# A change to a kernel

A Trainium2 kernel in Tile for eight cores. Each change is traced through the code before it is run; then its result is given, and at the end why.

## The reference

~~~python
import numpy as np
import jax
import jax.numpy as jnp
def _softmax(x, axis=-1):
    return jax.nn.softmax(x, axis=axis)
def _gelu(x):
    return jax.nn.gelu(x, approximate=True)
def _silu(x):
    return jax.nn.silu(x)
def _sigmoid(x):
    return jax.nn.sigmoid(x)
def _layernorm(x, axis=-1, eps=1e-05):
    m = jnp.mean(x, axis=axis, keepdims=True)
    v = jnp.var(x, axis=axis, keepdims=True)
    return (x - m) / jnp.sqrt(v + eps)
def _scatter_add(tgt, idx, src, axis=0):
    return tgt.at[idx].add(src)
def _segment_sum(src, seg, n):
    return jax.ops.segment_sum(src, seg, n)
kernel_name = 'mk_adj_preln_d1_adj_r2_12b02e'
def setup_float32(seed: int=0):
    np.random.seed(seed)
    _w = jnp.asarray
    def _rec_inputs():
        import jax
        import jax.numpy as jnp
        _gk = jax.random.key(0)
        x = 7.22e-05 + 1 * jax.random.normal(jax.random.fold_in(_gk, 1), (8, 1024, 256), jnp.float32)
        _w = (1.0 + jnp.arange(1024, dtype=jnp.float32)) ** (-0.5)
        _w = _w / _w.mean()
        _pij = jnp.clip(0.00390625 * _w[:, None] * _w[None, :], 0.0, 1.0)
        _a = jax.random.uniform(jax.random.fold_in(_gk, 2), (8, 1024, 1024)) < _pij
        _a = jnp.logical_or(_a, jnp.swapaxes(_a, -1, -2))
        _a = jnp.logical_or(_a, jnp.eye(1024, dtype=bool))
        _af = _a.astype(jnp.float32)
        _af = _af * jax.random.uniform(jax.random.fold_in(_gk, 3), (8, 1024, 1024), jnp.float32, 0.05, 1)
        adj = _af
        return (x, adj)
    x, adj = _rec_inputs()
    def _L0_gnn_setup():
        import jax, jax.numpy as jnp
        import numpy as np
        EPS_LN = 1e-05
        def hypergraph_conv(x, adj, W, b):
            N, C, _ = adj.shape
            H = (adj != 0).astype(x.dtype)
            w = adj.reshape(N, -1)[:, :C]
            xw = jnp.einsum('ncd,hd->nch', x, W)
            Dn = jnp.einsum('nce,ne->nc', H, w)
            Dn = jnp.where(Dn > 0, 1.0 / Dn, 0.0)
            Be = H.sum(axis=1)
            Be = jnp.where(Be > 0, 1.0 / Be, 0.0)
            m = Be[:, :, None] * jnp.einsum('nce,nch->neh', H, xw)
            out = Dn[:, :, None] * jnp.einsum('nce,neh->nch', H, m)
            return out + b
        def layer_norm(x, g, b):
            mu = jnp.mean(x, axis=-1, keepdims=True)
            var = jnp.var(x, axis=-1, keepdims=True)
            return (x - mu) * jax.lax.rsqrt(var + EPS_LN) * g + b
        key = jax.random.key(0)
        ks = jax.random.split(key, 4)
        N, C, Din, Dh, Dout = (16, 512, 256, 512, 256)
        x = jax.random.normal(ks[0], (N, C, Din), dtype=jnp.float32)
        adj = jax.random.uniform(ks[1], (N, C, C), dtype=jnp.float32, minval=0.1, maxval=1.0)
        W1 = jax.random.normal(ks[2], (Dh, Din), dtype=jnp.float32) * (1.0 / np.sqrt(Din))
        b1 = jnp.zeros((Dh,), dtype=jnp.float32)
        gamma = jnp.ones((Dh,), dtype=jnp.float32)
        beta = jnp.zeros((Dh,), dtype=jnp.float32)
        W2 = jax.random.normal(ks[3], (Dout, Dh), dtype=jnp.float32) * (1.0 / np.sqrt(Dh))
        b2 = jnp.zeros((Dout,), dtype=jnp.float32)
        return {'x': x, 'adj': adj, 'W1': W1, 'b1': b1, 'gamma': gamma, 'beta': beta, 'W2': W2, 'b2': b2}
    _L0_gnn_all = _L0_gnn_setup()
    _L0_gnn_in = {k: v for k, v in _L0_gnn_all.items() if k in ('W1', 'b1', 'gamma', 'beta', 'W2', 'b2')}
    del _L0_gnn_all
    return {'x': x, 'adj': adj, 'L0_gnn_W1': _L0_gnn_in['W1'], 'L0_gnn_b1': _L0_gnn_in['b1'], 'L0_gnn_gamma': _L0_gnn_in['gamma'], 'L0_gnn_beta': _L0_gnn_in['beta'], 'L0_gnn_W2': _L0_gnn_in['W2'], 'L0_gnn_b2': _L0_gnn_in['b2']}
def reference_float32(x, adj, L0_gnn_W1, L0_gnn_b1, L0_gnn_gamma, L0_gnn_beta, L0_gnn_W2, L0_gnn_b2):
    import jax
    import jax.numpy as jnp
    def _L0_gnn_ref(x, adj, W1, b1, gamma, beta, W2, b2):
        import jax, jax.numpy as jnp
        import numpy as np
        EPS_LN = 1e-05
        def hypergraph_conv(x, adj, W, b):
            N, C, _ = adj.shape
            H = (adj != 0).astype(x.dtype)
            w = adj.reshape(N, -1)[:, :C]
            xw = jnp.einsum('ncd,hd->nch', x, W)
            Dn = jnp.einsum('nce,ne->nc', H, w)
            Dn = jnp.where(Dn > 0, 1.0 / Dn, 0.0)
            Be = H.sum(axis=1)
            Be = jnp.where(Be > 0, 1.0 / Be, 0.0)
            m = Be[:, :, None] * jnp.einsum('nce,nch->neh', H, xw)
            out = Dn[:, :, None] * jnp.einsum('nce,neh->nch', H, m)
            return out + b
        def layer_norm(x, g, b):
            mu = jnp.mean(x, axis=-1, keepdims=True)
            var = jnp.var(x, axis=-1, keepdims=True)
            return (x - mu) * jax.lax.rsqrt(var + EPS_LN) * g + b
        h = jax.nn.relu(hypergraph_conv(x, adj, W1, b1))
        h = layer_norm(h, gamma, beta)
        y = hypergraph_conv(h, adj, W2, b2)
        return y + x
    h = jnp.maximum(_layernorm(x, axis=-1), 0.0)
    x = x + _L0_gnn_ref(h, adj, L0_gnn_W1, L0_gnn_b1, L0_gnn_gamma, L0_gnn_beta, L0_gnn_W2, L0_gnn_b2)
    return x
_drawn_inputs = setup_float32
def setup_float32(seed=0):
    import zlib
    import numpy as np
    out = dict(_drawn_inputs(seed))
    spreads = {'L0_gnn_b1': (0.0, 0.1),
     'L0_gnn_gamma': (1.0, 0.2),
     'L0_gnn_beta': (0.0, 0.1),
     'L0_gnn_b2': (0.0, 0.8)}
    factors = {}
    for name, (base, spread) in spreads.items():
        noise = np.random.default_rng([zlib.crc32(name.encode()), seed]).standard_normal(out[name].shape)
        drawn = base * np.exp(spread * noise) if base else spread * noise
        out[name] = jnp.asarray(drawn.astype(out[name].dtype))
    for name, factor in factors.items():
        out[name] = (out[name] * factor).astype(out[name].dtype)
    return out
def setup_inputs():
    return {k: jnp.asarray(v).astype(jnp.bfloat16) for k, v in setup_float32(0).items()}
def reference(**inputs):
    out = reference_float32(**{k: v.astype(jnp.float32) for k, v in inputs.items()})
    return jax.tree.map(lambda v: v.astype(jnp.bfloat16), out)
~~~

## The kernel

This version passes the check below.

~~~python
from concourse import bass, mybir
import concourse.tile as tile
from concourse.masks import make_identity
from concourse.libnrt import get_dma_mask_from_physical, logical_to_physical_core_id, PhysicalAddress
F32 = mybir.dt.float32
BF16 = mybir.dt.bfloat16
I32 = mybir.dt.int32
ACT = mybir.ActivationFunctionType
OP = mybir.AluOpType
ENG = mybir.EngineType
MESH = ("core_a", "core_b", "hbm")
P = 128
KB = 8
D = 256
HID = 512
EPS = 1e-5
TINY = 1.1754944e-38
def input_shard_spec():
    return {"x": (MESH, None, None), "adj": (MESH, None, None)}
def kernel(tc, ins, outs):
    nc = tc.nc
    x, adj = ins["x"], ins["adj"]
    W1, b1 = ins["L0_gnn_W1"], ins["L0_gnn_b1"]
    gamma, beta = ins["L0_gnn_gamma"], ins["L0_gnn_beta"]
    W2, b2 = ins["L0_gnn_W2"], ins["L0_gnn_b2"]
    out = outs[0]
    out_v = out.rearrange("r (k p) d -> p r k d", p=P)
    pe, dve, act, pool = nc.tensor, nc.vector, nc.scalar, nc.gpsimd
    with (
        tc.sbuf_pool(name="sb", bufs=1) as sb,
        tc.sbuf_pool(name="wk", bufs=3) as wk,
        tc.psum_pool(name="ps", bufs=1) as ps,
    ):
        every = [sb.tile([P, 8, D], BF16, name=f"every{k}") for k in range(KB)]
        y = [sb.tile([P, D], BF16, name=f"y{k}") for k in range(KB)]
        x_sb = sb.tile([P, KB, D], BF16, name="x_sb")
        adj_sb = sb.tile([P, KB, 1024], BF16, name="adj_sb")
        x_v = x[0].rearrange("(k p) d -> p k d", p=P)
        adj_v = adj[0].rearrange("(k p) e -> p k e", p=P)
        b1_sb = sb.tile([4, P], BF16, name="b1_sb")
        gamma_b = sb.tile([P, HID], BF16, name="gamma_b")
        w2_sb = sb.tile([P, 2, HID], BF16, name="w2_sb")
        wrow = sb.tile([P, 1024], BF16, name="wrow")
        vrow = sb.tile([1, 2 * HID + D], BF16, name="vrow")
        h0c = sb.tile([P, D], F32, name="h0c")
        beta_b = sb.tile([P, HID], BF16, name="beta_b")
        b2_b = sb.tile([P, D], BF16, name="b2_b")
        ident = sb.tile([P, P], BF16, name="ident")
        ones = sb.tile([P, 1], BF16, name="ones")
        epsc = sb.tile([P, 1], F32, name="epsc")
        junkw = sb.tile([P, 512], BF16, name="junkw")
        h_sb = sb.tile([P, KB, D + 8], BF16, name="h_sb")
        mv = sb.tile([P, KB, 2], F32, name="mv")
        rs = sb.tile([P, KB], F32, name="rs")
        nmr = sb.tile([P, KB], F32, name="nmr")
        H = sb.tile([P, KB, 1024], BF16, name="H")
        HT = sb.tile([P, KB, 1024], BF16, name="HT")
        deg = sb.tile([P, KB], F32, name="deg")
        Be = sb.tile([P, KB], F32, name="Be")
        m1 = sb.tile([P, KB, D], BF16, name="m1")
        Ds = sb.tile([P, KB], F32, name="Ds")
        Dr = sb.tile([P, KB], F32, name="Dr")
        Dn = sb.tile([P, KB], F32, name="Dn")
        Dnh = sb.tile([P, KB], BF16, name="Dnh")
        Dnb = sb.tile([P, 1024], F32, name="Dnb")
        dprod = sb.tile([P, KB, 1024], BF16, name="dprod")
        wmean = sb.tile([P, 2], F32, name="wmean")
        vec = sb.tile([P, 4], F32, name="vec")
        w1t = sb.tile([P, 2, HID], BF16, name="w1t")
        fold = sb.tile([P, 512], F32, name="fold")
        w2g = sb.tile([P, 2, HID], BF16, name="w2g")
        w2n = sb.tile([P, 2, HID], BF16, name="w2n")
        wsum = sb.tile([P, 2], F32, name="wsum")
        w2c = sb.tile([P, 4, D + 16], BF16, name="w2c")
        vcol = sb.tile([P, 2], F32, name="vcol")
        v_dram = tc.dram_tile([D], F32, name="v_dram")
        v_b = sb.tile([P, D], F32, name="v_b")
        base = sb.tile([P, KB, D], F32, name="base")
        xb = sb.tile([P, KB, D], F32, name="xb")
        tT = sb.tile([P, 2, 1024], BF16, name="tT")
        rT = sb.tile([P, 4, 1024], BF16, name="rT")
        r2T = sb.tile([P, 4, 1024], BF16, name="r2T")
        xw2 = sb.tile([P, KB, D], BF16, name="xw2")
        mom = sb.tile([P, KB, 2], F32, name="mom")
        var = sb.tile([P, KB], F32, name="var")
        rstd = sb.tile([P, KB], F32, name="rstd")
        m2 = sb.tile([P, KB, D], BF16, name="m2")
        Hb = lambda k, e: H[:, k, e * P : (e + 1) * P]
        b1c = lambda hb: vec[:, hb : hb + 1]
        def acc(shape, name, dt=F32):
            return ps.tile(shape, dt, name=name, tag="acc", bufs=7)
        def side(shape, name, dt=F32):
            return ps.tile(shape, dt, name=name, tag="side", bufs=1)
        def load(eng, t, src):
            eng.dma_start(out=t, in_=src)
        def bn(k):
            st = wk.tile([P, 6], F32, name="bst")
            dve.bn_stats(st[:], x_sb[:, k, :])
            return st
        def aggr(k, st):
            dve.bn_aggr(mv[:, k, :], st[:])
        def ln_root(lo, hi):
            act.activation(rs[:, lo:hi], mv[:, lo:hi, 1], ACT.Abs_reciprocal_sqrt, bias=epsc[:])
            pool.tensor_scalar(nmr[:, lo:hi], mv[:, lo:hi, 0], -1.0, None, OP.mult)
        def ln_coef(lo, hi):
            pool.tensor_tensor(nmr[:, lo:hi], nmr[:, lo:hi], rs[:, lo:hi], OP.mult)
        def norm_act(k):
            act.activation(h_sb[:, k, 0:D], x_sb[:, k, :], ACT.Relu, bias=nmr[:, k : k + 1], scale=rs[:, k : k + 1])
        def compare(k):
            dve.tensor_scalar(H[:, k, :], adj_sb[:, k, :], 0.0, None, OP.not_equal)
        def transpose_load(g):
            c, e = g // 2 * 512, g % 2 * 4
            nc.sync.dma_start_transpose(out=HT[:, e : e + 4, c : c + 512], in_=adj[0, c : c + 512, e * P : (e + 4) * P])
        def transpose_compare(g, i=None):
            c = g // 2 * 512
            for e in [g % 2 * 4 + 2 * j for j in range(2) if i is None or i == j]:
                dve.tensor_scalar(HT[:, e : e + 2, c : c + 512], HT[:, e : e + 2, c : c + 512], 0.0, None, OP.not_equal)
        sps = {}
        def s_row(k):
            for e in range(KB):
                if k == 0:
                    sps[e] = (side if e == KB - 1 else acc)([P, D + 1], "sp")
                pe.matmul(sps[e][:], lhsT=Hb(k, e), rhs=h_sb[:, k, 0 : D + 1], start=k == 0, stop=k == KB - 1)
        def s_out(es):
            for e in es:
                dve.tensor_scalar(deg[:, e : e + 1], sps[e][:, D : D + 1], 1.0, None, OP.max)
            for e in es:
                dve.reciprocal(Be[:, e : e + 1], deg[:, e : e + 1])
            for e in es:
                act.activation(m1[:, e, :], sps[e][:, 0:D], ACT.Copy, scale=Be[:, e : e + 1])
        def d_row(k):
            dve.scalar_tensor_tensor(dprod[:, k, :], H[:, k, :], 1.0, wrow[:], OP.mult, OP.mult, accum_out=Ds[:, k : k + 1])
        def d_prod(eng, k):
            eng.tensor_tensor(dprod[:, k, :], H[:, k, :], wrow[:], OP.mult)
        def d_fold(k):
            pool.tensor_tensor(fold[:], dprod[:, k, 0:512], dprod[:, k, 512:1024], OP.add)
            pool.tensor_tensor(fold[:, 0:D], fold[:, 0:D], fold[:, D : 2 * D], OP.add)
        def d_sum(k):
            act.activation(dprod[:, k, :], dprod[:, k, :], ACT.Copy, accum_out=Ds[:, k : k + 1])
        def dn(ch):
            ks = slice(ch * 4, ch * 4 + 4)
            dve.tensor_scalar(Dr[:, ks], Ds[:, ks], TINY, None, OP.max)
            dve.reciprocal(Dr[:, ks], Dr[:, ks])
            dve.scalar_tensor_tensor(Dn[:, ks], Ds[:, ks], 0.0, Dr[:, ks], OP.is_gt, OP.mult)
            dve.tensor_copy(Dnh[:, ks], Dn[:, ks])
        tps = {}
        def t_mm(ch, db, lo, hi):
            if lo == 0:
                tps[ch, db] = acc([P, 512], "tps")
            for e in range(lo, hi):
                pe.matmul(tps[ch, db][:], lhsT=m1[:, e, db * P : (db + 1) * P], rhs=HT[:, e, ch * 512 : (ch + 1) * 512], start=e == 0, stop=e == KB - 1)
        def t_out(ch, db):
            cs = slice(ch * 512, (ch + 1) * 512)
            dve.tensor_tensor(tT[:, db, cs], tps[ch, db][:], Dnb[:, cs], OP.mult)
        def dn_row(ch):
            dps = side([P, 512], "dps")
            for j in range(4):
                k = ch * 4 + j
                pe.matmul(dps[:, j * P : (j + 1) * P], lhsT=Dnh[:, k : k + 1].to_broadcast([P, P]), rhs=ident[:], start=j == 0, stop=j == 3)
            act.copy(Dnb[:, ch * 512 : (ch + 1) * 512], dps[:])
        def r_group(ch, hb):
            cs = slice(ch * 512, (ch + 1) * 512)
            rps = acc([P, 512], "rps")
            for db in range(2):
                pe.matmul(rps[:], lhsT=w1t[:, db, hb * P : (hb + 1) * P], rhs=tT[:, db, cs], start=db == 0, stop=db == 1)
            act.activation(rT[:, hb, cs], rps[:], ACT.Relu, bias=b1c(hb))
            dve.tensor_tensor(r2T[:, hb, cs], rT[:, hb, cs], rT[:, hb, cs], OP.mult)
        xps = {}
        def xw2_mm(k):
            xps[k] = (side if k == 7 else acc)([P, D + 2], "xps")
            for hb in range(4):
                pe.matmul(xps[k][:, 0 : D + 1], lhsT=rT[:, hb, k * P : (k + 1) * P], rhs=w2c[:, hb, 0 : D + 1], start=hb == 0, stop=False)
        def r2_sum(ch):
            cs = slice(ch * 512, (ch + 1) * 512)
            dve.tensor_tensor(r2T[:, 0:2, cs], r2T[:, 0:2, cs], r2T[:, 2:4, cs], OP.add)
            dve.tensor_tensor(r2T[:, 0, cs], r2T[:, 0, cs], r2T[:, 1, cs], OP.add)
        def xw2_ssq(k):
            pe.matmul(xps[k][:, D + 1 : D + 2], lhsT=r2T[:, 0, k * P : (k + 1) * P], rhs=ones[:], start=False, stop=True)
            dve.tensor_copy(mom[:, k, :], xps[k][:, D : D + 2])
        def norms(ch):
            ks = slice(ch * 4, ch * 4 + 4)
            dve.tensor_tensor(var[:, ks], mom[:, ks, 0], mom[:, ks, 0], OP.mult)
            dve.tensor_tensor(var[:, ks], mom[:, ks, 1], var[:, ks], OP.subtract)
            dve.tensor_scalar(var[:, ks], var[:, ks], 0.0, None, OP.max)
            act.activation(rstd[:, ks], var[:, ks], ACT.Abs_reciprocal_sqrt, bias=epsc[:])
        def xw2_out(k):
            if k % 2 == 0:
                act.activation(xw2[:, k, :], xps[k][:, 0:D], ACT.Copy, scale=rstd[:, k : k + 1])
            else:
                dve.tensor_scalar(xw2[:, k, :], xps[k][:, 0:D], rstd[:, k : k + 1], None, OP.mult)
        mps = {}
        def m_mm(e, lo, hi):
            if lo == 0:
                mps[e] = acc([P, D], "mps")
            for k in range(lo, hi):
                pe.matmul(mps[e][:], lhsT=Hb(k, e), rhs=xw2[:, k, :], start=k == 0, stop=k == KB - 1)
        def m_out(e):
            dve.scalar_tensor_tensor(m2[:, e, :], mps[e][:], Be[:, e : e + 1], v_b[:], OP.mult, OP.add)
        with tc.manual_schedule(engines={ENG.SP, ENG.PE, ENG.DVE, ENG.Activation, ENG.Pool}):
            row = lambda v: v.rearrange("(o d) -> o d", o=1)
            load(nc.sync, x_sb[:, 0:2, :], x_v[:, 0:2, :])
            xl = lambda k: load(nc.sync, x_sb[:, k : k + 2, :], x_v[:, k : k + 2, :])
            al = lambda k: load(nc.sync, adj_sb[:, k, :], adj_v[:, k, :])
            al(0)
            xl(2)
            al(1)
            xl(4)
            al(2)
            al(3)
            al(4)
            xl(6)
            load(nc.sync, vrow[:, 0:HID], row(gamma))
            for k in range(5, KB):
                al(k)
            load(nc.sync, b1_sb[:], b1.rearrange("(a p) -> a p", p=P))
            load(nc.sync, vrow[:, HID : 2 * HID], row(beta))
            load(nc.sync, vrow[:, 2 * HID :], row(b2))
            for g in range(3):
                transpose_load(g)
            load(nc.sync, w2_sb[:], W2.rearrange("(a p) d -> p a d", p=P))
            transpose_load(3)
            nc.sync.dma_start_transpose(out=w1t[:], in_=W1[:, :])
            dve.memset(junkw[:], 0.0)
            dve.memset(epsc[:], EPS)
            act.activation(rstd[:, 0:1], epsc[:], ACT.Abs_reciprocal_sqrt, bias=epsc[:])
            make_identity(nc, ident[:])
            pool.memset(h_sb[:, :, D : D + 1], 1.0)
            pool.memset(ones[:], 1.0 / HID)
            pool.memset(w2c[:, :, D : D + 1], 1.0 / HID)
            def warm(n):
                wps = side([P, 512], "wps")
                for i in range(n):
                    pe.matmul(wps[:], lhsT=junkw[:, 0:P], rhs=junkw[:], start=True, stop=True)
            warm(8)
            def ln(lo, hi):
                st = [bn(k) for k in range(lo, hi)]
                for k in range(lo, hi):
                    aggr(k, st[k - lo])
                ln_root(lo, hi)
                ln_coef(lo, hi)
            aggr(0, bn(0))
            act.activation(rs[:, 0:1], mv[:, 0:1, 1], ACT.Abs_reciprocal_sqrt, bias=epsc[:])
            dve.tensor_scalar(h0c[:], x_sb[:, 0, :], mv[:, 0, 0:1], None, OP.subtract)
            compare(0)
            act.activation(h_sb[:, 0, 0:D], h0c[:], ACT.Relu, scale=rs[:, 0:1])
            pool.partition_broadcast(wrow[:], adj_sb[0:1, 0, :])
            s_row(0)
            ln(1, 3)
            compare(1)
            norm_act(1)
            s_row(1)
            norm_act(2)
            ln(3, 5)
            compare(2)
            s_row(2)
            norm_act(3)
            norm_act(4)
            ln(5, 6)
            compare(3)
            s_row(3)
            norm_act(5)
            pool.partition_broadcast(gamma_b[:], vrow[:, 0:HID])
            compare(4)
            s_row(4)
            ln(6, 8)
            compare(5)
            s_row(5)
            norm_act(6)
            norm_act(7)
            compare(6)
            s_row(6)
            d_prod(dve, 0)
            d_sum(0)
            compare(7)
            s_row(7)
            for k in range(4, KB):
                d_prod(pool, k)
            d_fold(7)
            d_prod(dve, 1)
            s_out((0, 1))
            s_out((2, 3))
            transpose_compare(0, 0)
            transpose_compare(0, 1)
            s_out((4, 5))
            s_out((6, 7))
            d_row(2)
            d_sum(1)
            d_sum(4)
            transpose_compare(1)
            d_row(3)
            d_sum(5)
            transpose_compare(2)
            dn(0)
            for a in range(2):
                dve.scalar_tensor_tensor(w2g[:, a, :], w2_sb[:, a, :], 1.0, gamma_b[:], OP.mult, OP.mult, accum_out=wsum[:, a : a + 1])
            dve.tensor_scalar(wmean[:], wsum[:], 1.0 / HID, None, OP.mult)
            transpose_compare(3)
            t_mm(0, 0, 0, 4)
            t_mm(0, 1, 0, 4)
            t_mm(0, 0, 4, 8)
            t_mm(0, 1, 4, 8)
            t_mm(1, 0, 0, 4)
            dn_row(0)
            t_mm(1, 1, 0, 4)
            vps = acc([P, 4], "vps", BF16)
            pe.transpose(vps[:], b1_sb[:], ident[0:4, 0:4])
            t_out(0, 0)
            t_out(0, 1)
            d_sum(6)
            act.activation(fold[:, 0:D], fold[:, 0:D], ACT.Copy, accum_out=Ds[:, 7:8])
            act.copy(vec[:], vps[:])
            dn(1)
            for a in range(2):
                dve.tensor_scalar(w2n[:, a, :], w2g[:, a, :], wmean[:, a : a + 1], None, OP.subtract)
                nc.sync.dma_start_transpose(out=w2c[:, :, a * P : (a + 1) * P], in_=w2n[:, a, :])
            t_mm(1, 0, 4, 8)
            t_mm(1, 1, 4, 8)
            pool.partition_broadcast(beta_b[:], vrow[:, HID : 2 * HID])
            pool.partition_broadcast(b2_b[:], vrow[:, 2 * HID :])
            vprod = []
            for a in range(2):
                t = sb.tile([P, HID], F32, name=f"vprod{a}")
                pool.tensor_tensor(t[:], w2_sb[:, a, :], beta_b[:], OP.mult)
                vprod.append(t)
            pool.tensor_tensor(xb[:], x_sb[:], b2_b[:].unsqueeze(1).to_broadcast([P, KB, D]), OP.add)
            pool.tensor_tensor(base[:], xb[:], h_sb[:, :, 0:D], OP.add)
            r_group(0, 0)
            r_group(0, 1)
            dn_row(1)
            t_out(1, 0)
            t_out(1, 1)
            r_group(0, 2)
            r_group(0, 3)
            r2_sum(0)
            for hb in range(4):
                r_group(1, hb)
            r2_sum(1)
            for a in range(2):
                act.activation(vprod[a][:], vprod[a][:], ACT.Copy, accum_out=vcol[:, a : a + 1])
            nc.sync.dma_start(out=v_dram[:].rearrange("(a p) -> p a", p=P), in_=vcol[:])
            nc.sync.dma_start(out=v_b[:], in_=row(v_dram).to_broadcast([P, D]))
            for ch in range(2):
                for k in range(ch * 4, ch * 4 + 4):
                    xw2_mm(k)
                for k in range(ch * 4, ch * 4 + 4):
                    xw2_ssq(k)
                norms(ch)
                for k in range(ch * 4, ch * 4 + 4):
                    xw2_out(k)
            for e in range(4):
                m_mm(e, 0, 4)
            for e in range(4):
                m_mm(e, 4, 8)
                m_out(e)
            for e in range(4, KB):
                m_mm(e, 0, KB)
                m_out(e)
            for k in range(KB):
                yps = acc([P, D], "yps")
                for e in range(KB):
                    pe.matmul(yps[:], lhsT=HT[:, e, k * P : (k + 1) * P], rhs=m2[:, e, :], start=e == 0, stop=e == KB - 1)
                dve.scalar_tensor_tensor(y[k][:], yps[:], Dn[:, k : k + 1], base[:, k, :], OP.mult, OP.add)
        with tc.collective(replica_groups=[list(range(8))], shared_outs=[t[:] for t in every], sems=KB) as cc:
            for arm in tc.SwitchCoreId([ENG.Pool, ENG.SP], n=256):
                rank = arm.logical % 8
                src = int(arm) % 128
                dst = logical_to_physical_core_id(arm.logical - rank, arm.node_id_4, trn_type="TRN2")
                if rank == 0:
                    cc.wait_entry_barrier(synchronizes=[t[:] for t in every])
                    inc = 0
                    for r in range(1, 8):
                        other = logical_to_physical_core_id(arm.logical + r, arm.node_id_4, trn_type="TRN2")
                        inc += get_dma_mask_from_physical(other, dst).bit_count()
                    for k in range(2):
                        nc.sync.dma_start(out=out_v[:, 0, k, :], in_=y[k][:])
                    for k in range(KB):
                        if k >= 2:
                            nc.sync.dma_start(out=out_v[:, 0, k, :], in_=y[k][:])
                        cc.wait_inc(cc.sems[k], inc, acquire=[every[k][:]])
                        nc.sync.dma_start(out=out_v[:, 1:8, k, :], in_=every[k][:, 1:8, :])
                else:
                    pa = PhysicalAddress.from_phys(dst, node_id=arm.node_id_4)
                    mask = get_dma_mask_from_physical(src, dst)
                    for k in range(KB):
                        cc.remote_dma(
                            every[k][:, rank, :], y[k][:], remote_sem=cc.sems[k],
                            pid=pa.pnc, routing_id=pa.rid, dma_engine_mask=mask,
                        )
~~~

## The check

Each version is built for the chip and then run in the instruction-level simulator with its race detector on. The run must end, and the outputs must be finite and agree with the reference within bounds. A version can fail by a data race, a semaphore race, a deadlock, NaN or inf, wrong values, a read of memory that it has not written, or a refusal by the build. The simulator fills memory that was never written with NaN and refuses most reads of bytes that still belong to an earlier tile. Tile gives a tile its slot at its first write; tiles of one tag take their slots in the order in which the code first writes them, while other ready work may be reordered; a deadlock over slots is found when the kernel is built.

## Change 1, to the kernel above

~~~diff
--- before.py
+++ after.py
@@ -41,7 +41,7 @@
         gamma_b = sb.tile([P, HID], BF16, name="gamma_b")
         w2_sb = sb.tile([P, 2, HID], BF16, name="w2_sb")
         wrow = sb.tile([P, 1024], BF16, name="wrow")
-        vrow = sb.tile([1, 2 * HID + D], BF16, name="vrow")
+        seed = sb.tile([P, 1024 + HID], BF16, name="seed")
         h0c = sb.tile([P, D], F32, name="h0c")
         beta_b = sb.tile([P, HID], BF16, name="beta_b")
         b2_b = sb.tile([P, D], BF16, name="b2_b")
@@ -108,6 +108,8 @@
             act.activation(h_sb[:, k, 0:D], x_sb[:, k, :], ACT.Relu, bias=nmr[:, k : k + 1], scale=rs[:, k : k + 1])
         def compare(k):
             dve.tensor_scalar(H[:, k, :], adj_sb[:, k, :], 0.0, None, OP.not_equal)
+        def spread(t, lo, hi):
+            dve.stream_shuffle(t[:].bitcast(F32), seed[:, lo:hi].bitcast(F32), [0] * 32)
         def transpose_load(g):
             c, e = g // 2 * 512, g % 2 * 4
             nc.sync.dma_start_transpose(out=HT[:, e : e + 4, c : c + 512], in_=adj[0, c : c + 512, e * P : (e + 4) * P])
@@ -209,21 +211,24 @@
             al(3)
             al(4)
             xl(6)
-            load(nc.sync, vrow[:, 0:HID], row(gamma))
-            for k in range(5, KB):
-                al(k)
+            load(nc.sync, seed[0:P:32, 0:1024], adj[0, 0:1, :].to_broadcast([4, 1024]))
+            al(5)
+            al(6)
+            load(nc.sync, seed[0:P:32, 1024:], row(gamma).to_broadcast([4, HID]))
             load(nc.sync, b1_sb[:], b1.rearrange("(a p) -> a p", p=P))
-            load(nc.sync, vrow[:, HID : 2 * HID], row(beta))
-            load(nc.sync, vrow[:, 2 * HID :], row(b2))
+            al(7)
             for g in range(3):
                 transpose_load(g)
             load(nc.sync, w2_sb[:], W2.rearrange("(a p) d -> p a d", p=P))
             transpose_load(3)
             nc.sync.dma_start_transpose(out=w1t[:], in_=W1[:, :])
+            load(nc.sync, beta_b[:], row(beta).to_broadcast([P, HID]))
+            load(nc.sync, b2_b[:], row(b2).to_broadcast([P, D]))
             dve.memset(junkw[:], 0.0)
             dve.memset(epsc[:], EPS)
             act.activation(rstd[:, 0:1], epsc[:], ACT.Abs_reciprocal_sqrt, bias=epsc[:])
             make_identity(nc, ident[:])
+            pool.memset(seed[:], 0.0)
             pool.memset(h_sb[:, :, D : D + 1], 1.0)
             pool.memset(ones[:], 1.0 / HID)
             pool.memset(w2c[:, :, D : D + 1], 1.0 / HID)
@@ -243,7 +248,6 @@
             dve.tensor_scalar(h0c[:], x_sb[:, 0, :], mv[:, 0, 0:1], None, OP.subtract)
             compare(0)
             act.activation(h_sb[:, 0, 0:D], h0c[:], ACT.Relu, scale=rs[:, 0:1])
-            pool.partition_broadcast(wrow[:], adj_sb[0:1, 0, :])
             s_row(0)
             ln(1, 3)
             compare(1)
@@ -259,11 +263,11 @@
             compare(3)
             s_row(3)
             norm_act(5)
-            pool.partition_broadcast(gamma_b[:], vrow[:, 0:HID])
             compare(4)
             s_row(4)
             ln(6, 8)
             compare(5)
+            spread(wrow, 0, 1024)
             s_row(5)
             norm_act(6)
             norm_act(7)
@@ -291,6 +295,7 @@
             d_sum(5)
             transpose_compare(2)
             dn(0)
+            spread(gamma_b, 1024, 1024 + HID)
             for a in range(2):
                 dve.scalar_tensor_tensor(w2g[:, a, :], w2_sb[:, a, :], 1.0, gamma_b[:], OP.mult, OP.mult, accum_out=wsum[:, a : a + 1])
             dve.tensor_scalar(wmean[:], wsum[:], 1.0 / HID, None, OP.mult)
@@ -315,8 +320,6 @@
                 nc.sync.dma_start_transpose(out=w2c[:, :, a * P : (a + 1) * P], in_=w2n[:, a, :])
             t_mm(1, 0, 4, 8)
             t_mm(1, 1, 4, 8)
-            pool.partition_broadcast(beta_b[:], vrow[:, HID : 2 * HID])
-            pool.partition_broadcast(b2_b[:], vrow[:, 2 * HID :])
             vprod = []
             for a in range(2):
                 t = sb.tile([P, HID], F32, name=f"vprod{a}")
~~~

### Trace

1. The diff, hunk by hunk.
 - `vrow` [1, 1280] BF16 goes; `seed` [P, 1536] BF16 comes.
 - `spread` is new: a DVE `stream_shuffle` with mask `[0] * 32` from `seed` columns into a whole tile, both bitcast to F32.
 - SP queue: the gamma load into `vrow` becomes two loads into `seed[0:P:32, ...]`, namely row 0 of `adj` into columns 0..1023 and gamma into columns 1024..1535. `al(7)` moves behind `b1_sb`. beta and b2 become broadcast DMAs after the `w1t` transpose.
 - Pool queue: `pool.memset(seed[:], 0.0)` is inserted after `make_identity`.
 - The `partition_broadcast` calls for `wrow`, `gamma_b`, `beta_b` and `b2_b` are removed.
 - `spread(wrow, 0, 1024)` is inserted after `compare(5)`, and `spread(gamma_b, 1024, 1024 + HID)` after `dn(0)`.
 No PSUM bank or collective semaphore is touched.

2. Space. `vrow` cost 2560 bytes per partition and `seed` costs 3072, so growth is 512 bytes. The large tiles add up to about 191 KB against roughly 213 KB usable, so this closes.

3. Seed loads, shapes. `seed[0:P:32, 0:1024]` names partitions 0, 32, 64 and 96, which is 4 rows of 1024. The source `adj[0, 0:1, :].to_broadcast([4, 1024])` is 4 by 1024. The gamma pair is 4 by 512 on both sides. The stride over partitions is in dim 0 of the pattern, on a DMA, and no later dim steps partitions. Each destination element is named once; only the source repeats, which the Trainium skill's DMA page permits. This closes.

4. The shuffle. `wrow[:]` bitcast is [P, 512] F32 and `seed[:, 0:1024]` bitcast is [P, 512] F32. For gamma both sides are [P, 256]. Column 1024 starts at byte 2048, a multiple of 4. The mask selects index 0 of the 32 partitions in each quadrant, and the seeded partitions 0, 32, 64 and 96 are precisely those. If `seed` still holds its loaded rows, every partition of `wrow` receives row 0 of `adj`. Both operands are SBUF on DVE and start at partition 0. The shape and lane logic closes; what `seed` contains at that moment remains open.

5. Who writes `seed`, in traced order? First, in the SP section:
 `load(nc.sync, seed[0:P:32, 0:1024], adj[0, 0:1, :].to_broadcast([4, 1024]))`
 then
 `load(nc.sync, seed[0:P:32, 1024:], row(gamma).to_broadcast([4, HID]))`.
 After the remaining SP loads come the two DVE memsets, the activation, `make_identity(nc, ident[:])`, and only then
 `pool.memset(seed[:], 0.0)`.
 So the memset stands later in the code than both DMAs, and it covers all 128 partitions and all 1536 columns, including the four loaded rows.

6. Question: could the memset run first because Pool is idle early while the DMA takes time? Tile records write-after-write dependencies from the traced order and generates the semaphores. The memset overlaps bytes that the two earlier DMAs write, so it must wait for both completions. The manual schedule fixes each engine's order; it does not turn a later traced write into an earlier one. The order is therefore DMA, DMA, memset, and no line between the memset and the spreads writes `seed` again. On every schedule `seed` is all zeros when `spread` reads it. The same tracking orders the accesses, so there is no race.

7. Can that wait deadlock? The memset waits for SP DMAs 11 or so deep in the queue. The SP loads before the gamma seed write fresh tiles and wait for nothing from Pool. Pool's `h_sb[:, :, D : D + 1]` memset is delayed, so `s_row(0)` starts later, but it does start. No cycle exists.

8. Following the zeros. `spread(wrow, 0, 1024)` sets `wrow` to 0.
 - `d_prod(dve, 0)`, `d_row(2)` and the Pool products give `dprod` = 0, and every `Ds[:, k]` for k = 0, a middle 3, and 7 (via `fold`) is 0.
 - In `dn`, `Dr` = max(0, TINY) = 1.18e-38; the reciprocal is about 8.5e37, within float32 range, so finite. `Dn` = (0 > 0) * 8.5e37 = 0.
 - `Dnb` = 0, so `tT` = 0 and `rT` = relu(b1), finite.
 - `var` is clamped at 0 and `epsc` is added, so `rstd` is finite.
 - `gamma_b` = 0 makes `w2g`, `wmean`, `w2n` and the transposed part of `w2c` zero, so `xw2` = 0. `m2` reduces to `v_b`, which is finite.
 - The final line `yps * Dn + base` gives exactly `base` = x + b2 + h.
 No NaN or inf arises.

9. Is the lost term visible? The reference adds Dn * sum of H * m, with row 0 of `adj` holding values between 0.05 and 1. Row 0 always has its diagonal and is dense relative to others, so `Dn` is nonzero for rows that meet its support. The mean of W2 applied to layer-normed features, divided by a weighted degree that is smaller than the plain degree, is not negligible beside x + h + b2: relu activations share a common direction which averaging over hyperedges keeps. The whole convolution vanishes from every output block on all eight cores, so values differ widely, though finitely.

10. Remaining places. `al(7)` still precedes `compare(7)` and `transpose_load(0)`. `beta_b[:]` gets [P, HID] from `row(beta).to_broadcast([P, HID])`, and `b2_b[:]` gets [P, D]; both are whole writes before `vprod` and `xb` read them. Their SP position before the `w2n` transposes waits on nothing cyclic. `wrow` is written by `spread` before its first reader `d_prod(dve, 0)`, and `gamma_b` before the `w2g` loop. No remaining reference to `vrow` is left. The removed `partition_broadcast` calls carried only the waits that Tile regenerates for the new writers.

11. Weighing. One fault is certain: the whole-tile memset of `seed` is traced after the loads and is ordered after them, so the adjacency row and gamma are erased before both shuffles. A lesser doubt is whether the builder accepts the F32 bitcast shuffle or the strided-partition DMA destination; nothing printed refuses either. The expected failure is finite but wrong output, with the second convolution missing.

Verdict before the run: it gives wrong values (chance of passing: 4 in 100).

### Result

The version gave wrong values.

~~~text
AssertionError: relative error 9.962305e-01 > 2e-2
assert 0.996230541927028 < 0.02
~~~

## Trying a fix

Steps 5, 6 and 8 found it: `pool.memset(seed[:], 0.0)` is traced after both loads into `seed`, hence the relative error 9.962305e-01 against 2e-2. The repair must trace the memset before those loads, and keep it because the shuffles read every partition.

~~~diff
--- before.py
+++ after.py
@@ -212,4 +212,5 @@
             al(4)
             xl(6)
+            pool.memset(seed[:], 0.0)
             load(nc.sync, seed[0:P:32, 0:1024], adj[0, 0:1, :].to_broadcast([4, 1024]))
             al(5)
@@ -229,5 +230,4 @@
             act.activation(rstd[:, 0:1], epsc[:], ACT.Abs_reciprocal_sqrt, bias=epsc[:])
             make_identity(nc, ident[:])
-            pool.memset(seed[:], 0.0)
             pool.memset(h_sb[:, :, D : D + 1], 1.0)
             pool.memset(ones[:], 1.0 / HID)
~~~

The memset becomes Pool's first instruction and waits for nothing, and the two loads then overwrite partitions 0, 32, 64 and 96 before either `spread` reads them. No space is added and no cycle arises. The remaining doubt is the F32 view of BF16 pairs: a zero high half beside a nonzero low half is a subnormal, which a shuffle must carry unchanged. The zeros of the failed run never tested that, but a shuffle should move bits. Chance of passing: 88 in 100.

The patched version passed the check.

The pass confirms that clearing `seed` before both loads cures the fault, and that the F32 shuffle of real BF16 pairs stays within the bounds in the simulator; the patched version was not run on a chip. It does not show that each subnormal pair keeps its bits. Both loads now wait for the memset, an order that they need, and the SP loads queued behind them are held with them. No part of the change is given up.

## Why change 1 failed

The rule that decides: Tile keeps two writes of the same bytes in traced order, also across engines and under a manual schedule, so the last traced write stands. It comes from the code's order together with Tile's dependency tracking.

Before the change no clear touched `vrow`: its loads wrote all that the broadcasts read from it.

A chip would likely be harmed too, since the generated semaphores enforce the same order there. That is not run on a chip.

The trace in hindsight. The trace's forecast was right. Steps 5 and 6 decided it, and step 8 carries the zeros to a finite `base`.

Step 7 is only loose in "SP DMAs 11 or so deep": the `adj` row load is the 10th on SP and the gamma load, which the memset also awaits, is the 13th. Step 9 is false in "row 0 of `adj` holding values between 0.05 and 1": `adj` is masked, so the row also holds zeros. Its size for the lost term was a guess; the message confirms that it is large.

Step 11's doubt closes: the build accepted the strided `seed` loads and the F32 shuffle already in the failing version, and the patched version passes with both unchanged.

To carry over. When a tile is cleared whole and filled in part by other writes, such as DMA loads, compare the traced place of the clear with that of those writes: Tile keeps that order, even across engines, so a later clear erases the data without any race.
